# A change to a kernel

A Trainium2 kernel in Tile. Each change is traced through the code before it is run; then its result is given, and at the end why.

## The inputs

From the reference program:

~~~python
kernel_name = 'mk_prb_d2_jaxref_r8_89f004'
~~~

The reference program's inputs, by name, type and shape:

~~~text
L0_attn_x: float32 [2, 1024, 128]
L0_attn_bv_q: float32 [16, 8]
L0_attn_bv_k: float32 [16, 8]
L0_attn_bv_v: float32 [16, 8]
L0_ffn_gw: float32 [128, 32]
L0_ffn_gb: float32 [32]
L0_ffn_w1: float32 [32, 128, 64]
L0_ffn_b1: float32 [32, 64]
L0_ffn_w3: float32 [32, 128, 64]
L0_ffn_b3: float32 [32, 64]
L0_ffn_w2: float32 [32, 64, 128]
L0_ffn_b2: float32 [32, 128]
L0_ffn_sw1: float32 [128, 128]
L0_ffn_sb1: float32 [128]
L0_ffn_sw3: float32 [128, 128]
L0_ffn_sb3: float32 [128]
L0_ffn_sw2: float32 [128, 128]
L0_ffn_sb2: float32 [128]
L1_attn_pos_emb_k: float32 [256, 8]
L1_attn_Wq: float32 [128, 128]
L1_attn_Wk: float32 [128, 128]
L1_attn_Wv: float32 [128, 128]
L1_attn_Wproj: float32 [128, 128]
L1_ffn_gate_w: float32 [16, 128]
L1_ffn_gate_bias: float32 [16]
L1_ffn_gate_proj: float32 [16, 176, 128]
L1_ffn_up_proj: float32 [16, 176, 128]
L1_ffn_down_proj: float32 [16, 128, 176]
L1_ffn_shared_gate_w: float32 [352, 128]
L1_ffn_shared_up_w: float32 [352, 128]
L1_ffn_shared_down_w: float32 [128, 352]
~~~

## The kernel

This version passes the check below. Parts that the changes do not touch are left out, as marked.

~~~python
import math
from contextlib import ExitStack
from functools import partial
import concourse.bass as bass
import concourse.tile as tile
from concourse import mybir
from concourse.masks import make_identity
from concourse._compat import with_exitstack
F32 = mybir.dt.float32
I32 = mybir.dt.int32
AF = mybir.ActivationFunctionType
ALU = mybir.AluOpType
# ... lines 13 to 15 left out
P = 128
D = 128
B = 2
T = 1024
NT = T // P
TB = 512
NB = T // TB
H = 16
HD = D // H
NS = 4
NG = 4
EPS = 1e-5
BIG = 3.0e38
E0, I0, K0, G0, KG0 = 32, 64, 4, 8, 4
E1, I1, K1, G1, KG1 = 16, 176, 4, 4, 2
M0 = E0 * I0 // P
SH1 = 2 * I1
I1R = I1 - P
IU = I1 + I0
WX = IU + P + D
NBLK = (B * T * K1 + E1 * (P - 1)) // P
NTT = B * NT
NBLK0 = -(-((T * K0 + E0 * (P - 1)) // P) // 4) * 4
NQ0 = NBLK0 // 4
W = 512
NEAR = 3 * P
RAD = 128
@with_exitstack
def fused_layers_kernel(ctx: ExitStack, tc: tile.TileContext, a: dict, out: bass.AP):
    nc = tc.nc
    const = ctx.enter_context(tc.tile_pool(name="const", bufs=1))
    l1w = ctx.enter_context(tc.tile_pool(name="w1pool", bufs=1, side="right"))
    moe_pool = tc.tile_pool(name="moe", bufs=2, side="right")
# ... lines 49 to 71 stand in the diff
    def load(pool, name, shape, src=None):
        t = pool.tile(shape, F32, tag=name, name=name, bufs=1)
        nc.sync.dma_start(t, a[name] if src is None else src)
        return t
    def load_row(pool, name, n):
        return load(pool, name, [P, n], a[name].partition_broadcast(P))
    xs = [l0.tile([P, NT, D], F32, tag=f"x{b}", name=f"x{b}") for b in range(B)]
    for b, q in ((0, 0), (0, 1), (1, None)):
        t = slice(0, NT) if q is None else slice(4 * q, 4 * q + 4)
        nc.sync.dma_start(xs[b][:, t, :], a["x"][b].rearrange("(i p) d -> p i d", p=P)[:, t, :])
# ... lines 82 to 95 left out
    gate_w = load(l1w, "gate_w", [P, E1])
    gate_b = load_row(l1w, "gate_b", E1)
    sgw = load(moe, "sgw", [P, SH1])
    suw = load(moe, "suw", [P, SH1])
    sdw = moe.tile([P, 3, D], F32, tag="sdw", name="sdw", bufs=1)
# ... lines 101 to 115 left out
    def sign(src, name):
        pos_ = const.tile([P, 1], F32, tag=name + "p", name=name + "p")
        neg_ = const.tile([P, 1], F32, tag=name + "n", name=name + "n")
        sg = const.tile([P, 1], F32, tag=name + "s", name=name + "s")
# ... lines 120 to 138 left out
    for s in range(NS):
        rows = ident.rearrange("p (r c) -> p r c", r=NG)[:, :, aux[s]:aux[s] + 1]
        nc.vector.tensor_reduce(is_aux[:, s:s + 1], rows, AX.XY, ALU.add)
        nc.vector.tensor_copy(
            pick.rearrange("p (r s d) -> p r s d", r=NG, s=NS)[:, :, s, :],
            rows.to_broadcast([P, NG, HD]),
        )
    nc.vector.tensor_scalar(not_aux, is_aux, -1.0, 1.0, ALU.mult, ALU.add)
    k_add = const.tile([P, 2, NS], F32, tag="k_add", name="k_add")
    for i, col in enumerate((lo_col, hi_col)):
        nc.vector.tensor_scalar(k_add[:, i, :], not_aux, col, None, ALU.mult)
# ... lines 150 to 160 left out
    lower = l1w.tile([P, E1, E1], F32, tag="lower", name="lower")
    nc.gpsimd.memset(lower, 1.0)
    nc.gpsimd.affine_select(out=lower, in_=lower, pattern=[[1, E1], [-1, E1]], compare_op=ALU.is_ge,
# ... lines 164 to 166 left out
    block_no = l1w.tile([P, NBLK], F32, tag="block_no", name="block_no")
    nc.gpsimd.iota(block_no, [[1, NBLK]], base=0, channel_multiplier=0, allow_small_or_imprecise_dtypes=True)
    zeros = const.tile([P, D], F32, tag="zeros", name="zeros")
    nc.gpsimd.memset(zeros, 0.0)
    upto = l0.tile([E0, E0], F32, tag="upto", name="upto")
    nc.vector.tensor_add(upto, ahead[0:E0, 0:E0], ident[0:E0, 0:E0])
    before = l0.tile([E0, E0], F32, tag="before", name="before")
# ... lines 174 to 185 stand in the diff
        c = slice(tiles[0], tiles[-1] + 1)
        nc.vector.tensor_scalar(var[:, c], mv[:, c, 1], EPS, None, ALU.add)
        bits = t.bitcast(I32)[:, c]
        nc.vector.tensor_scalar(bits, var.bitcast(I32)[:, c], 1, None, ALU.arith_shift_right)
        nc.vector.tensor_scalar(rstd.bitcast(I32)[:, c], bits, -1.0, float(0x5F3759DF), ALU.mult, ALU.add)
        nc.vector.tensor_scalar(var[:, c], var[:, c], -0.5, None, ALU.mult)
        for _ in range(3):
# ... lines 193 to 198 stand in the diff
                ALU.subtract, ALU.mult,
            )
    def transpose_tokens(xn, xT, blocks=range(NB)):
        for q in blocks:
            ps = quads(small())
            for i in range(4):
                t = 4 * q + i
                nc.tensor.transpose(ps[:, i, :], xn[:, t * D:(t + 1) * D], ident)
            dst = quads(xT[:, q * TB:(q + 1) * TB])
            if q % 2:
                nc.scalar.copy(dst, ps)
# ... lines 210 to 213 left out
    def top_k(work, n_rows, n, k, pool, tag, each=None):
# ... lines 215 to 218 left out
        for j in range(k):
            yield
            nc.vector.tensor_reduce(best, work, AX.X, ALU.max)
            nc.vector.tensor_tensor(eq, work, spread(best, n), ALU.is_equal)
            nc.vector.tensor_tensor(eq, eq, order, ALU.mult)
            yield
# ... lines 225 to 250 left out
    def top_groups(sc, n, g, k, pool, tag, extra=0):
        v = sc.rearrange("p t (g m) -> p (t g) m", g=g)
# ... lines 253 to 258 left out
        yield
# ... lines 260 to 267 left out
        return (yield from top_k(gs, NT, g, k, pool, tag + "k"))
    def gate_logits(xT, w, n):
        ps = small()[:, 0:NT * n].rearrange("p (t n) -> p t n", n=n)
        for i in range(NT):
            nc.tensor.matmul(ps[:, i, :], xT[:, i * P:(i + 1) * P], w, start=True, stop=True)
        return ps
    def keep_rows(eng, dst, y, rows, first):
        if first:
            eng.tensor_scalar(dst, y, rows, None, ALU.mult)
        else:
            eng.scalar_tensor_tensor(dst, y, rows, dst, ALU.mult, ALU.add)
    units, opened, closed, last_exp = [], [], [0], {}
    later = []
    def ffn_block(parts, xT, yT, bias_mm, out_bias):
        held = {}
        for i, part in enumerate(parts):
# ... lines 284 to 306 stand in the diff
        h = opened[closed[0]]
        opened[closed[0]] = None
        closed[0] += 1
        if first:
            held["y"] = small() if last else psum["ffn"].tile([P, TB], F32, tag="ffn", name="ffn")
        y = held["y"]
        nc.tensor.matmul(y, w2m, h[0:m], start=first, stop=last and bias_mm is None)
        if last:
            yT = yT()
            if bias_mm is not None:
                nc.tensor.matmul(y, *bias_mm(), start=False, stop=True)
            if out_bias is not None:
                nc.vector.tensor_scalar(yT, y, out_bias, None, ALU.add)
            else:
                nc.scalar.copy(yT, y)
    slots_x = dram.tile([-(-NBLK // 4) * 4 * P, D], F32, tag="slots_x", name="slots_x")
    wx = dram.tile([E1 * P, WX], F32, tag="wx", name="wx")
    wd = dram.tile([E1 * P, D], F32, tag="wd", name="wd")
    slots_y = dram.tile([-(-NBLK // 4) * 4 * P, D], F32, tag="slots_y", name="slots_y")
# ... lines 326 to 328 left out
    xn0, xT0, cwT0 = {}, {}, {}
    U32 = mybir.dt.uint32
    def regroup0(i):
        by_row = wx0.rearrange("(e p) w -> p e w", p=P)
        if i < 2:
            nc.sync.dma_start(by_row[:, :, P + i * I0:P + (i + 1) * I0],
                              a[("w1", "w3")[i]].rearrange("p (e w) -> p e w", e=E0))
        else:
            lo, c = ((0, slice(0, P)), (I0, slice(2 * P, 3 * P)))[i - 2]
            nc.sync.dma_start(wx0.rearrange("(e p) w -> e p w", p=P)[:, lo:lo + I0, c],
                              a["w2"].rearrange("(e p) d -> e p d", p=I0))
            nc.sync.dma_start(by_row[I0 - lo:P - lo, :, c], zeros[0:I0].unsqueeze(1).to_broadcast([I0, E0, D]))
    def clear0(b, i):
        nc.sync.dma_start(slots0_x[b][8 * i * P:8 * (i + 1) * P, :].rearrange("(i p) d -> p i d", p=P),
                          zeros.unsqueeze(1).to_broadcast([P, 8, D]))
    def of_quad(slots, g):
        return slots[4 * g * P:4 * (g + 1) * P, :].rearrange("(p i) d -> p i d", p=P)
    def paced(d):
        tc.add_manual_dep(d.ins, last_exp["name"], mybir.DependencyInfo(
            mybir.DependencyClass.Sync, mybir.DependencyReason.SCHED_ONLY), reason="pace")
# ... lines 349 to 355 stand in the diff
        transpose_tokens(xn0[b], xT0[b], blocks)
    cw_of = {}
    def gate0(b):
        ps = gate_logits(xT0[b], gw, E0)
        sc = l0.tile([P, NT, E0], F32, tag="sc", name="sc")
        red = l0.tile([P, NT], F32, tag="red", name="red")
        work = l0.tile([P, NT, E0 + 4], F32, tag="work", name="work")
        nc.vector.tensor_tensor(sc, ps, gb.unsqueeze(1).to_broadcast([P, NT, E0]), ALU.add)
        nc.vector.tensor_reduce(red, sc, AX.X, ALU.max)
        nc.vector.tensor_tensor(sc, sc, spread(red, E0), ALU.subtract)
        nc.scalar.activation(sc, sc, AF.Exp)
        yield
        nc.vector.tensor_reduce(red, sc, AX.X, ALU.add)
        nc.vector.reciprocal(red, red)
        nc.vector.tensor_tensor(sc, sc, spread(red, E0), ALU.mult)
        yield
        gs = yield from top_groups(sc, E0, G0, KG0, l0, "g0", 4)
# ... lines 373 to 375 left out
        yield from replaced4(gs, best, drop)
        keep, less = (l0.tile([P, NT, G0], F32, tag=n, name=n) for n in ("keep", "less"))
        nc.vector.tensor_scalar(keep, drop[:, :, 0:G0], GONE, None, ALU.is_equal)
        nc.vector.tensor_scalar(less, keep, -1.0, BIG, ALU.add, ALU.mult)
        wide = [P, NT, G0, E0 // G0]
        s4, w4 = (t.rearrange("p t (g m) -> p t g m", g=G0) for t in (sc, work[:, :, 0:E0]))
        nc.vector.tensor_tensor(w4, s4, keep.unsqueeze(3).to_broadcast(wide), ALU.mult)
        nc.vector.tensor_tensor(w4, w4, less.unsqueeze(3).to_broadcast(wide), ALU.add)
        yield
        index = l0.tile([P, NT, 8], U32, tag="index0", name="index0")
        which = l0.tile([P, NT, K0], F32, tag="which0", name="which0")
        for t in range(NT):
            nc.vector.max(best[:, t, :], work[:, t, 0:E0])
            nc.vector.max_index(index[:, t, :], best[:, t, :], work[:, t, 0:E0])
            if t % 4 == 3:
                yield
        nc.vector.tensor_copy(which, index[:, :, 0:K0])
        nc.vector.tensor_copy(share0[b], best[:, :, 0:K0])
        for j in range(K0):
            nc.vector.tensor_tensor(chosen0[j], number.unsqueeze(1).to_broadcast([P, NT, E0]),
                                    spread(which[:, :, j], E0), ALU.is_equal)
            if j % 2:
                yield
        nc.vector.tensor_add(some0, chosen0[0], chosen0[1])
        nc.vector.tensor_add(some0, some0, chosen0[2])
        yield
        nc.vector.tensor_add(some0, some0, chosen0[3])
        cw = cw_of[b] = l0.tile([P, NT, E0], F32, tag=f"cw{b}", name="cw")
        nc.vector.tensor_mul(cw, some0, sc)
    chosen0 = [l0.tile([P, NT, E0], F32, tag=f"chosen0{j}", name=f"chosen0{j}") for j in range(K0)]
    some0 = l0.tile([P, NT, E0], F32, tag="some0", name="some0")
    share0, slot0 = ([moe.tile([P, NT, K0], dt, tag=f"{n}{b}", name=n, bufs=1) for b in range(B)]
# ... lines 408 to 411 left out
    def turned_biases():
        t = l0.tile([M0, 2, P], F32, tag="b13", name="b13")
        ps = quads(small())
        for i, bias in enumerate((b1, b3)):
            nc.tensor.transpose(ps[0:M0, i, :], bias, ident)
        nc.vector.tensor_copy(t, ps[0:M0, 0:2, :])
        b13.append(t)
    counted, hot = {}, {}
    def weights_turned0(b, q):
        cwT0[b, q] = l0.tile([E0, TB], F32, tag="cwT", name="cwT")
        ps = quads(small())
        for i in range(4):
            nc.tensor.transpose(ps[0:E0, i, :], cw_of[b][:, 4 * q + i, :], ident)
        nc.vector.tensor_copy(quads(cwT0[b, q]), ps[0:E0])
    def sort0(b):
        ps = psum["ffn"].tile([P, TB], F32, tag="ffn", name="counts")
        n_at = NT * E0
        at = ps[:, 0:n_at]
        some = some0.rearrange("p t e -> p (t e)")
        col = l0.tile([E0, 2], F32, tag="sort_col", name="sort_col")
        full = l0.tile([E0, NT], F32, tag="sort_full", name="sort_full")
        n_blk = l0.tile([E0, 1], F32, tag="sort_blk", name="sort_blk")
        wide = l0.tile([E0, P], F32, tag="work", name="sort_wide")
        past = l0.tile([E0, NBLK0], F32, tag="sc", name="sort_past")
        for t in range(NT):
            nc.tensor.matmul(ps[0:E0, n_at:n_at + 1], some0[:, t, :], ones[:, 0:1], start=(t == 0), stop=(t == NT - 1))
        nc.tensor.matmul(at, ahead, some, start=True, stop=False, skip_group_check=True)
# ... lines 439 to 443 left out
        nc.vector.tensor_reduce(n_blk, full, AX.X, ALU.add)
        nc.vector.tensor_scalar(wide, ones[0:E0, :], n_blk, None, ALU.mult)
        yield
# ... lines 447 to 452 left out
        yield
        nc.tensor.matmul(ps[:, n_at + 8:n_at + 8 + NBLK0], ones[0:E0, :], past, start=True, stop=True)
        slot = l0.tile([P, NT, K0], F32, tag="slot0f", name="slot0f")
        for j in range(K0):
            nc.vector.tensor_mul(some, chosen0[j].rearrange("p t e -> p (t e)"), at)
            nc.vector.tensor_reduce(slot[:, :, j], some0, AX.X, ALU.add)
            if j % 2:
                yield
# ... lines 461 to 468 left out
        row = l0.tile([P, NBLK0], F32, tag="row0f", name="row0f")
# ... lines 470 to 474 left out
    def biased0(b):
        ps = small()
        for m in range(2):
            for h in range(2):
                for i in range(2):
                    nc.tensor.matmul(
                        ps[I0 * h:I0 * (h + 1), m * NBLK0 // 2:(m + 1) * NBLK0 // 2], b13[0][:, m, I0 * i:I0 * (i + 1)],
# ... lines 482 to 485 left out
    def scatter0(b, i):
        t, j = i // K0, i % K0
        d = nc.gpsimd.indirect_dma_start(
            slots0_x[b][:, :], bass.IndirectOffsetOnAxis(ap=slot0[b][:, t, j:j + 1], axis=0),
            xn0[b][:, t * D:(t + 1) * D], None
        )
        tc.declare_no_dep(d.ins, group=f"scatters0{b}", reason="every choice has a slot of its own")
# ... lines 493 to 495 left out
    quad_w, quad_x, quad_xT, quad_h = {}, {}, {}, {}
    def fetch0(b, g):
        w = l0.tile([P, 4, 2 * P], F32, tag="bw0", name="bw0", bufs=5)
        _, rows = nc.values_load_multi_w_load_instructions(
            row0[b][0:1, 4 * g:4 * g + 4], engines=[mybir.EngineType.SP], min_val=0, max_val=(E0 - 1) * P,
            skip_runtime_bounds_check_because="no more than the last expert's by the minimum above",
        )
        x = l0.tile([P, 4, P], F32, tag="bx0", name="bx0", bufs=3)
# ... lines 504 to 507 left out
        for k, row in enumerate(rows):
            nc.sync.dma_start(w[:, k, :], wx0[bass.ds(row, P), k % 2 * P:(k % 2 + 2) * P])
        quad_w[b, g], quad_x[b, g] = w, x
    def turn0(b, g):
        ps = quads(small())
# ... lines 513 to 519 stand in the diff
        w, xT = quad_w[b, g], quad_xT.pop((b, g))
        for j in range(2):
            for m in range(2):
                for h in range(2):
                    c = (1 - h) * P + m * I0
                    nc.tensor.matmul(ps[I0 * h:I0 * (h + 1), m, j, :], w[:, 2 * j + h, c:c + I0],
                                     xT[:, 2 * j + h, :], start=True, stop=True)
        sg, quad_h[b, g] = (moe.tile([P, 2, P], F32, tag="h", name=n, bufs=4) for n in ("bsg0", "bh0"))
        for j in range(2):
            ba, bb = (bias0[b][:, m, 2 * g + j:2 * g + j + 1] for m in range(2))
            e = nc.scalar.activation(sg[:, j, :], ps[:, 0, j, :], AF.Sigmoid, bias=ba)
            last_exp["name"] = e.ins.name
            nc.vector.scalar_tensor_tensor(sg[:, j, :], ps[:, 0, j, :], ba, sg[:, j, :], ALU.add, ALU.mult)
            nc.vector.scalar_tensor_tensor(quad_h[b, g][:, j, :], ps[:, 1, j, :], bb, sg[:, j, :], ALU.add, ALU.mult)
    def outputs0(b, g):
        ps = small()
        w, h = quad_w.pop((b, g)).rearrange("p i c -> p (i c)"), quad_h.pop((b, g))
        for j in range(2):
# ... lines 538 to 551 stand in the diff
        paced(d)
        fetched0[b, i] = y
    def gathered0(b, i):
        t, j = i // K0, i % K0
        x = (x2s[b] if (b, t // 4) in merged else xs[b])[:, t, :]
        nc.vector.scalar_tensor_tensor(x, fetched0.pop((b, i)), share0[b][:, t, j:j + 1], x, ALU.mult, ALU.add)
    def blocks0(b):
        parts = [(P, sw1, sw3, sw2, sb1, sb3)]
        def output(q):
            yT0[b, q] = moe.tile([P, TB], F32, tag="yT0", name="yT")
            return yT0[b, q]
        for q in range(NB):
# ... lines 564 to 569 stand in the diff
        b, s, q, kt = steps0[i]
        if kt == 0:
# ... lines 572 to 589 stand in the diff
                out=at[:, :, off:off + P], in_=at[:, :, off:off + P], pattern=[[0, NG], [1, P]],
                compare_op=ALU.is_ge, fill=0.0, base=0, channel_multiplier=-1,
            )
        at_of[i] = at
    def values0(i):
        b, s, q, kt = steps0[i]
        off = max(0, kt * P - q * TB)
        last = 4 * (q + 1) - 1
        if kt == 0:
            y_of[b, s, q] = acc()
        y, at = y_of[b, s, q], at_of.pop(i)
        for r in range(NG):
            nc.tensor.matmul(
                y[32 * r:32 * r + 32, off:TB], xn0[b][:, kt * P + 32 * r:kt * P + 32 * r + 32],
                at[:, r, off:TB], start=(kt == 0), stop=(kt == last),
            )
        if kt == last:
            if s == q == 0:
                attn0[b] = l0.tile([P, T], F32, tag="attn", name="attn")
            keep_rows(nc.vector, attn0[b][:, q * TB:(q + 1) * TB], y, msv[:, s:s + 1], s == 0)
    def added0(b, blocks=range(NB)):
        for q in blocks:
            nc.gpsimd.tensor_add(yT0[b, q], yT0[b, q], attn0[b][:, q * TB:(q + 1) * TB])
    def merged0(b, blocks):
        if b not in x2s:
            x2s[b] = const.tile([P, NT, D], F32, tag=f"x2{b}", name=f"x2{b}")
        for q in blocks:
            ps = quads(small())
            for i in range(4):
# ... lines 619 to 628 stand in the diff
        transpose_tokens(xn1[b], xT1[b], blocks)
    chosen = [l1w.tile([P, NTT, E1], F32, tag=f"chosen{j}", name=f"chosen{j}") for j in range(K1)]
    share = l1w.tile([P, NTT, K1], F32, tag="share", name="share")
    def gate1(b):
        ps = gate_logits(xT1[b], gate_w, E1)
        sc = l1w.tile([P, NT, E1], F32, tag="sc", name="sc1")
        sf = l1w.tile([P, NT, E1], F32, tag="sf", name="sf1")
        red = l1w.tile([P, NT], F32, tag="red", name="red1")
        nc.scalar.activation(sc, ps, AF.Sigmoid)
        nc.vector.tensor_tensor(sf, sc, gate_b.unsqueeze(1).to_broadcast([P, NT, E1]), ALU.add)
        keep = yield from top_groups(sf, E1, G1, KG1, l1w, "g1")
        wide = [P, NT * G1, E1 // G1]
        kw = keep.rearrange("p t g -> p (t g)").unsqueeze(2).to_broadcast(wide)
        s4 = sf.rearrange("p t (g m) -> p (t g) m", g=G1)
        nc.vector.tensor_tensor(s4, s4, kw, ALU.mult)
        mine = slice(b * NT, (b + 1) * NT)
        yield from top_k(sf, NT, E1, K1, l1w, "e1", [t[:, mine, :] for t in chosen])
        for j in range(K1):
            nc.vector.tensor_mul(sf, chosen[j][:, mine, :], sc)
            nc.vector.tensor_reduce(share[:, mine, j], sf, AX.X, ALU.add)
            yield
        nc.vector.tensor_reduce(red, share[:, mine, :], AX.X, ALU.add)
        nc.vector.tensor_scalar(red, red, 1e-20, None, ALU.add)
        nc.vector.reciprocal(red, red)
        nc.vector.tensor_tensor(share[:, mine, :], share[:, mine, :], spread(red, K1), ALU.mult)
    slot_of = l1w.tile([P, NTT, K1], U32, tag="slot_of", name="slot_of")
    weight_row = l1w.tile([1, NBLK], U32, tag="weight_row", name="weight_row")
    def sort1():
        wide = [P, NTT, E1]
        some = l1w.tile(wide, F32, tag="some", name="some")
        at = l1w.tile(wide, F32, tag="at", name="at1")
        count = l1w.tile([P, 4, E1], F32, tag="count", name="count")
        n_tok, n_blk, start_, end_ = (count[:, i, :] for i in range(4))
        slot = l1w.tile([P, NTT, K1], F32, tag="slot", name="slot")
# ... lines 663 to 667 left out
        ps = small()
# ... lines 669 to 702 left out
        row = l1w.tile([P, NBLK], F32, tag="row", name="row")
# ... lines 704 to 719 left out
    def regroup(i):
        by_row = wx.rearrange("(e p) w -> p e w", p=P)
        down = a["dproj"].rearrange("(e i) d -> e i d", i=I1)
        gate, up = (a[n].rearrange("p (e w) -> p e w", e=E1) for n in ("gproj", "uproj"))
        if i == 0:
            nc.sync.dma_start(by_row[:, :, 0:I1], gate)
        elif i == 1:
            nc.sync.dma_start(by_row[:, :, I1:IU], up[:, :, I1 - I0:])
            nc.sync.dma_start(by_row[:, :, IU:IU + P], up[:, :, 0:P])
        elif i == 2:
            nc.sync.dma_start(wx.rearrange("(e p) w -> e p w", p=P)[:, :, IU + P:], down[:, 0:P, :])
        else:
            nc.sync.dma_start(wd.rearrange("(e p) d -> e p d", p=P)[:, 0:I1R, :], down[:, P:, :])
    scatters, fetched = [], {}
    def scatter(i):
        t, j = i // K1, i % K1
        x = xn1[t // NT][:, (t % NT) * D:(t % NT + 1) * D]
        d = nc.gpsimd.indirect_dma_start(
            slots_x[:, :], bass.IndirectOffsetOnAxis(ap=slot_of[:, t, j:j + 1], axis=0), x, None
        )
        tc.declare_no_dep(d.ins, group="scatters", reason="every choice has a slot of its own")
# ... lines 741 to 743 left out
    def gather(i):
        t, j = i // K1, i % K1
        y = pools["late"].tile([P, D], F32, tag="got", name="got", bufs=6)
        d = nc.gpsimd.indirect_dma_start(
            y, None, slots_y[:, :], bass.IndirectOffsetOnAxis(ap=slot_of[:, t, j:j + 1], axis=0)
# ... lines 749 to 751 left out
    def gathered(i):
        t, j = i // K1, i % K1
        x = x2s[t // NT][:, t % NT, :]
        y = fetched.pop(i)
        nc.gpsimd.tensor_scalar(y, y, share[:, t, j:j + 1], None, ALU.mult)
        nc.gpsimd.tensor_add(x, x, y)
        if t < NT and j == K1 - 1 and t % 4 == 3:
            result(0, t // 4)
    def result(b, q):
# ... lines 761 to 774 stand in the diff
                held[k // 2] = const.tile([P, T], F32, tag=("xn10", "xn11", "xT10", "xT11")[k // 2], name="blockw")
            t = held[k // 2]
        else:
# ... lines 778 to 794 stand in the diff
        if g < 2:
            t = quads(pools["late"].tile([P, TB], F32, tag=("x0", "yu")[g], name="bx"))
        else:
            t = quads(held["p"][0][:, T + TB * (g % 2):T + TB * (g % 2 + 1)])
# ... lines 799 to 802 left out
        block_x[g] = t
    def turn_x(g):
        if 4 * g >= NBLK:
            return
        ps = quads(small())
        x = block_x.pop(g)
        for i in range(4):
            nc.tensor.transpose(ps[:, i, :], x[:, i, :], ident)
        t = quads(held["p"][1][:, T + TB * (g % 2):T + TB * (g % 2 + 1)])
        nc.scalar.copy(t, ps)
        block_xT[g] = t
    def hidden(j):
        n = min(2, NBLK - 2 * j)
# ... lines 816 to 822 stand in the diff
        h = pools["late"].tile([P, 2, P], F32, tag="bh", name="bh", bufs=3)[:, 0:n, :]
        c = RING * P + 2 * P * (j % 4)
        h2 = held["rel"][:, c:c + 2 * P].rearrange("p (k c) -> p k c", c=P)[:, 0:n, :]
        g2, u2 = slice(0, I1R), slice(I0, I0 + I1R)
        nc.scalar.activation(h, ps[:, 0:n, :], AF.Sigmoid)
        nc.scalar.activation(h2[g2], ps2[g2], AF.Sigmoid)
        nc.vector.tensor_mul(h, ps[:, 0:n, :], h)
# ... lines 830 to 836 stand in the diff
            i = 2 * j + k
# ... lines 838 to 857 stand in the diff
            if j >= 2:
# ... lines 859 to 864 stand in the diff
    yT1 = {}
    def folded1(b, q):
        ps = quads(small())
        for i in range(4):
            nc.tensor.transpose(ps[:, i, :], yT1[b, q][:, i * P:(i + 1) * P], ident)
        x = x2s[b][:, 4 * q:4 * q + 4, :]
        nc.vector.tensor_add(x, x, ps)
    def blocks1(b, blocks=range(NB)):
# ... lines 873 to 876 left out
        def output(q):
            yT1[b, q] = moe.tile([P, TB], F32, tag="yT", name="yT")
# ... lines 879 to 889 left out
    def opened1():
        pools["l1"] = ctx.enter_context(tc.tile_pool(name="l1", bufs=1))
# ... lines 892 to 896 left out
                negmax[s, i] = t
    def bounce_rows(i):
        t = dram.tile([NG, P, W], F32, tag=f"bounce{i}", name=f"bounce{i}")
        for r in range(NG):
# ... lines 901 to 910 stand in the diff
        qf = early.tile([P, T], F32, tag="qf", name="qf")
        kf = early.tile([P, T], F32, tag="kf", name="kf")
        v = early.tile([P, NT, D], F32, tag="vf", name="vf")
        for q in range(NB):
            c = slice(q * TB, (q + 1) * TB)
            ps = small()
            nc.tensor.matmul(ps, wq, xT1[b][:, c], start=True, stop=True)
            nc.scalar.mul(qf[:, c], ps, 1.0 / math.sqrt(HD))
            ps = small()
            nc.tensor.matmul(ps, wk, xT1[b][:, c], start=True, stop=True)
            nc.scalar.copy(kf[:, c], ps)
            ps = quads(small())
# ... lines 923 to 925 left out
            nc.scalar.copy(v[:, 4 * q:4 * q + 4, :], ps)
        full[b] = qf, kf, v
    def queries(b, s):
        qs = early.tile([P, T], F32, tag="qs", name="qs", bufs=2)
        nc.vector.tensor_scalar(qs, full[b][0], mask[:, s:s + 1], None, ALU.mult)
        head[b, s] = (qs,)
    def operands(b, s):
        l1 = pools["l1"]
        _, kf, v = full[b]
        ks = []
        for i, name in enumerate(("kls", "khs")):
            t = l1.tile([P, T], F32, tag=name, name=name, bufs=2)
            nc.gpsimd.tensor_scalar(t, kf, not_aux[:, s:s + 1], k_add[:, i, s:s + 1], ALU.mult, ALU.add)
            ks.append(t)
        vs = l1.tile([P, NT, D], F32, tag="vs", name="vs", bufs=2)
        nc.gpsimd.tensor_copy(vs, v)
        ones = vs.rearrange("p t (r c) -> p t r c", r=NG)[:, :, :, aux[s]:aux[s] + 1]
# ... lines 943 to 945 left out
    def by_position(n, pair):
        b, s, q = groups[n]
        qs = head[b, s][0]
        ps = [t.rearrange("p (j w) -> p j w", j=2) for t in four_banks()]
# ... lines 950 to 954 left out
        rel = early.tile([P, 2 * NG * NEAR], F32, tag="rel", name="rel")
        rel = rel.rearrange("p (j r w) -> p j r w", j=2, r=NG)
# ... lines 957 to 984 left out
    def scan(n, i, half):
        b, s, q = groups[n]
        l1 = pools["l1"]
        qs, kl, kh, _ = head[b, s]
        qt = 4 * q + i
        ps = four_banks()
# ... lines 991 to 1025 left out
        ps = small()
# ... lines 1027 to 1033 left out
    def scores(n, kt):
        b, s, q = groups[n]
        _, kl, kh, _ = head[b, s]
        ps = [small() for _ in range(NG)]
# ... lines 1038 to 1078 left out
        for dst, rows in zip(attn[b], (mask, is_aux)):
# ... lines 1080 to 1089 left out
    def project(b, q):
        y = attn[b][0]
        ps = quads(small())
# ... lines 1093 to 1095 left out
        x = x2s[b][:, 4 * q:4 * q + 4, :]
# ... lines 1097 to 1102 left out
    for n, (b, s, q) in enumerate(groups):
        t0 = 8 * n - LEAD
        if q == 0:
            if s == 0:
                at_step(t0 - 8, projections, b)
            at_step(t0 - 7, queries, b, s)
# ... lines 1109 to 1111 left out
    N_ATT = len(steps0)
    extra = {}
    def at(c, f, *args, slot=0):
        extra.setdefault((c, slot), []).append((f, args))
    def one_part(gen):
        next(gen, None)
    MID, END = 1, 2
    FIRST, LAST = range(NT // 2), range(NT // 2, NT)
    def every(c0, gen, per):
        for n in range(24):
            at(c0 + int(n / per), one_part, gen, slot=MID)
# ... lines 1123 to 1201 stand in the diff
    for n, pair in ((0, 0), (0, 1), (1, 0)):
        at(N_ATT + 3, near_by, n, pair)
    at(N_ATT + 3, cleared1)
    SCAN = N_ATT + 5
    for m in range(LEAD):
        at(SCAN + m, scan, m // 8, m % 8 // 2, m % 2, slot=END)
    at(SCAN + 1, turned1, 1, (1,), slot=MID)
    at(SCAN + 2, blocks1, 1, (1,))
    at(SCAN + 2, by_position, 1, 1, slot=MID)
    for i in range(3):
        at(SCAN + 3 + 2 * i, open_unit, nc.gpsimd, slot=MID)
        at(SCAN + 5 + 2 * i, close_unit, slot=END)
    at(SCAN + 6, queries, 0, 1)
    at(SCAN + 6, operands, 0, 1)
    at(SCAN + 8, augment, 0, slot=MID)
    def events(c, slot):
        for f, args in extra.get((c, slot), ()):
            f(*args)
    with tc.manual_schedule(engines={mybir.EngineType.PE}):
        for c in range(max(extra)[0] + 1):
            events(c, 0)
# ... lines 1223 to 1230 stand in the diff
                if entry[0] < 0:
                    later.remove(entry)
                    entry[1](*entry[2])
        for _, f, args in later:
# ... lines 1235 to 1241 stand in the diff
    left, right, whole = slice(0, TB // 2), slice(TB // 2, TB), slice(0, TB)
    def is_near(t):
        if t >= N_STEPS:
            return False
        q = groups[t // 8][2]
        return any(abs(4 * q + i - t % 8) <= 1 for i in range(4))
    SORT, SCATTER, EXPERTS = 1, 33, 8 * len(groups) // B + 3
    aside = {}
    def beside(t, f, *args):
        aside.setdefault(t, []).append((f, args))
    def routing():
        yield from gate1(1)
        yield from sort1()
    route = routing()
    def route_on(last=False):
        for _ in route:
            if not last:
                return
    for t in range(SORT, SCATTER - 1):
        for i in range(1 + (t % 4 == 0)):
            beside(t, route_on)
    beside(SCATTER - 1, route_on, True)
    for i in range(NTT * K1):
# ... lines 1265 to 1274 stand in the diff
            if t == EXPERTS:
                values((t - 1) // 8, (t - 1) % 8, whole)
                experts()
            before = begin.get(t, ())
            for f, args in before:
                if f is not positions:
# ... lines 1281 to 1283 left out
            n, kt = (t - 1) // 8, (t - 1) % 8
            halved = 0 < kt and t != EXPERTS and t + 1 < N_STEPS and not is_near(t + 1) and not before
            if t and t != EXPERTS:
                values(n, kt, left if halved else whole)
# ... lines 1288 to 1290 left out
            if halved:
                values(n, kt, right)
            for f, args in before:
                if f is positions:
# ... lines 1295 to 1311 left out
def kernel(**inputs):
# ... lines 1313 to 1352 left out
    for name, v in laid.items():
        v = np.ascontiguousarray(v)
        arrays[f"in_{name}_dram"] = v
        args[name] = nc.dram_tensor(
# ... lines 1357 to 1363 left out
~~~

## The check

Each version is built for the chip and then run in the instruction-level simulator with its race detector on. The run must end, and the outputs must be finite and agree with the reference within bounds. A version can fail by a data race, a semaphore race, a deadlock, NaN or inf, wrong values, a read of memory that it has not written, or a refusal by the build. The simulator fills memory that was never written with NaN and refuses most reads of bytes that still belong to an earlier tile. Tile gives a tile its slot at its first write; tiles of one tag take their slots in the order in which the code first writes them, while other ready work may be reordered; a deadlock over slots is found when the kernel is built.

## Change 1, to the kernel above

~~~diff
--- before.py
+++ after.py
@@ -49,23 +49,19 @@
     moe = moe_pool.__enter__()
     dram = ctx.enter_context(tc.tile_pool(name="dram", bufs=1, space=DRAM))
     psum = {}
-    def psum_pools(n_big, n_acc, n_ffn, n_sm):
+    def psum_pools(n_acc, n_ffn, n_sm):
         held = ExitStack()
-        for name, n in (("big", n_big), ("acc", n_acc), ("ffn", n_ffn), ("sm", n_sm)):
+        for name, n in (("acc", n_acc), ("ffn", n_ffn), ("sm", n_sm)):
             if n:
                 psum[name] = held.enter_context(tc.tile_pool(name=f"ps_{name}{n_sm}", bufs=n, space=PSUM))
         return held
-    def big():
-        return psum["big"].tile([P, 2, TB], F32, tag="big", name="big")
     def acc():
         return psum["acc"].tile([P, TB], F32, tag="acc", name="acc")
     def small():
-        if "sm" not in psum:
-            return big()[:, 0, :]
         return psum["sm"].tile([P, TB], F32, tag="sm", name="sm")
     def quads(t):
         return t.rearrange("p (i c) -> p i c", c=P)
-    banks = psum_pools(3, 1, 1, 0)
+    banks = psum_pools(1, 1, 6)
     early = ctx.enter_context(tc.tile_pool(name="early", bufs=1))
     l0_pool = tc.tile_pool(name="l0", bufs=1)
     l0 = l0_pool.__enter__()
@@ -174,12 +170,13 @@
     nc.vector.tensor_scalar(before, ahead[0:E0, 0:E0], float(P), None, ALU.mult)
     twice = l0.tile([M0, 2], F32, tag="twice", name="twice")
     nc.gpsimd.iota(twice, [[1, 2]], base=0, channel_multiplier=2, allow_small_or_imprecise_dtypes=True)
-    def layernorm(x, xn, pool, tiles=range(NT)):
+    def layernorm(x, xn, pool, tiles):
         st = pool.tile([P, NT, 6], F32, tag="ln_st", name="ln_st")
         mv = pool.tile([P, NT, 2], F32, tag="ln_mv", name="ln_mv")
         for i in tiles:
             nc.vector.bn_stats(st[:, i, :], x[:, i, :])
             nc.vector.bn_aggr(mv[:, i, :], st[:, i, :])
+        yield
         var = pool.tile([P, NT], F32, tag="ln_var", name="ln_var")
         t = pool.tile([P, NT], F32, tag="ln_t", name="ln_t")
         rstd = pool.tile([P, NT], F32, tag="ln_rstd", name="ln_rstd")
@@ -193,6 +190,7 @@
             nc.vector.tensor_mul(t[:, c], rstd[:, c], rstd[:, c])
             nc.vector.tensor_mul(t[:, c], t[:, c], var[:, c])
             nc.vector.scalar_tensor_tensor(rstd[:, c], t[:, c], 1.5, rstd[:, c], ALU.add, ALU.mult)
+        yield
         for i in tiles:
             nc.vector.tensor_scalar(
                 xn[:, i * D:(i + 1) * D], x[:, i, :], mv[:, i, 0:1], rstd[:, i:i + 1],
@@ -284,23 +282,23 @@
             units.append((part, xT, held, i == 0, i == len(parts) - 1, yT, bias_mm, out_bias))
     def open_unit(weigh=nc.gpsimd):
         (m, wa, wb, w2m, ba, bb), xT = units[len(opened)][:2]
-        hh = big()
-        nc.tensor.matmul(hh[0:m, 0, :], wa, xT, start=True, stop=True)
-        nc.tensor.matmul(hh[0:m, 1, :], wb, xT, start=True, stop=True)
+        ga, up = small()[0:m], small()[0:m]
+        nc.tensor.matmul(ga, wa, xT, start=True, stop=True)
+        nc.tensor.matmul(up, wb, xT, start=True, stop=True)
         sg = moe.tile([P, TB], F32, tag="sg", name="sg")
         t = moe.tile([P, TB], F32, tag="t", name="t")
         h = moe.tile([P, TB], F32, tag="h", name="h", bufs=4)
         if ba is None:
-            e = nc.scalar.activation(sg[0:m], hh[0:m, 0, :], AF.Sigmoid)
+            e = nc.scalar.activation(sg[0:m], ga, AF.Sigmoid)
             last_exp["name"] = e.ins.name
             if weigh is nc.gpsimd:
-                nc.scalar.copy(t[0:m], hh[0:m, 1, :])
-            nc.vector.tensor_mul(sg[0:m], hh[0:m, 0, :], sg[0:m])
-            weigh.tensor_mul(h[0:m], t[0:m] if weigh is nc.gpsimd else hh[0:m, 1, :], sg[0:m])
+                nc.scalar.copy(t[0:m], up)
+            nc.vector.tensor_mul(sg[0:m], ga, sg[0:m])
+            weigh.tensor_mul(h[0:m], t[0:m] if weigh is nc.gpsimd else up, sg[0:m])
         else:
-            nc.scalar.activation(sg[0:m], hh[0:m, 0, :], AF.Sigmoid, bias=ba)
-            nc.vector.scalar_tensor_tensor(t[0:m], hh[0:m, 0, :], ba, sg[0:m], ALU.add, ALU.mult)
-            nc.vector.scalar_tensor_tensor(h[0:m], hh[0:m, 1, :], bb, t[0:m], ALU.add, ALU.mult)
+            nc.scalar.activation(sg[0:m], ga, AF.Sigmoid, bias=ba)
+            nc.vector.scalar_tensor_tensor(t[0:m], ga, ba, sg[0:m], ALU.add, ALU.mult)
+            nc.vector.scalar_tensor_tensor(h[0:m], up, bb, t[0:m], ALU.add, ALU.mult)
         opened.append(h)
     def close_unit():
         (m, _, _, w2m, _, _), _, held, first, last, yT, bias_mm, out_bias = units[closed[0]]
@@ -349,7 +347,7 @@
     def normed0(b, tiles):
         if b not in xn0:
             xn0[b] = l0.tile([P, T], F32, tag=f"xn{b}", name=f"xn{b}")
-        layernorm(xs[b], xn0[b], l0, tiles)
+        yield from layernorm(xs[b], xn0[b], l0, tiles)
     def turned0(b, blocks):
         if b not in xT0:
             xT0[b] = l0.tile([P, T], F32, tag=f"xT{b}", name=f"xT{b}")
@@ -513,7 +511,7 @@
         x = quad_x.pop((b, g))
         for i in range(4):
             nc.tensor.transpose(ps[:, i, :], x[:, i, :], ident)
-        quad_xT[b, g] = moe.tile([P, 4, P], F32, tag="sg", name="bxT0")
+        quad_xT[b, g] = moe.tile([P, 4, P], F32, tag=("sg", "t")[g // 2 % 2], name="bxT0")
         nc.vector.tensor_copy(quad_xT[b, g], ps)
     def hidden0(b, g):
         ps = psum["ffn"].tile([P, TB], F32, tag="ffn", name="hidden").rearrange("p (m j c) -> p m j c", m=2, j=2)
@@ -538,14 +536,14 @@
             both = w[:, 4 * P * j:4 * P * (j + 1)].rearrange("p (k c) -> p k c", c=P)[:, 0:4:3, :]
             nc.tensor.matmul(ps[:, 2 * P * j:2 * P * (j + 1)].rearrange("p (k c) -> p k c", c=P), h[:, j, :], both,
                              start=True, stop=True)
-        y = moe.tile([P, 4, P], F32, tag="cb", name="by0", bufs=3)
+        y = moe.tile([P, 4, P], F32, tag="cb", name="by0", bufs=2)
         nc.scalar.copy(y, quads(ps))
         nc.sync.dma_start(of_quad(slots0_y[b], g), y)
     x2s, xT1, xn1 = {}, {}, {}
     fetched0, merged = {}, set()
     def gather0(b, i):
         t, j = i // K0, i % K0
-        y = moe.tile([P, D], F32, tag="got0", name="got0", bufs=6)
+        y = moe.tile([P, D], F32, tag="got0", name="got0", bufs=9)
         d = nc.gpsimd.indirect_dma_start(
             y, None, slots0_y[b][:, :], bass.IndirectOffsetOnAxis(ap=slot0[b][:, t, j:j + 1], axis=0)
         )
@@ -564,6 +562,7 @@
             ffn_block(parts, xT0[b][:, q * TB:(q + 1) * TB], partial(output, q),
                       lambda q=q: (b2, cwT0.pop((b, q))), sb2)
     attn0, yT0, masked, y_of, at_of = {}, {}, {}, {}, {}
+    LAG2 = 72
     steps0 = [(b, s, q, kt) for b in range(B) for q in range(NB) for s in range(NS)
               for kt in range(4 * (q + 1))]
     def scores0(i):
@@ -572,18 +571,20 @@
             masked[b, s] = l0.tile([P, TB], F32, tag="qm", name="qm", bufs=2)
             nc.vector.tensor_scalar(masked[b, s], xT0[b][:, q * TB:(q + 1) * TB], mqk[:, s:s + 1], None, ALU.mult)
         off = max(0, kt * P - q * TB)
-        halves = [big(), big()]
-        for r in (2, 3, 0, 1):
+        ps = four_banks()
+        for r in range(NG):
             g = slice(32 * r, 32 * r + 32)
             nc.tensor.matmul(
-                halves[r // 2][:, r % 2, off:TB], xT0[b][g, kt * P:(kt + 1) * P],
+                ps[r][:, off:TB], xT0[b][g, kt * P:(kt + 1) * P],
                 masked[b, s][g, off:TB], start=True, stop=True,
             )
-        at = l0.tile([P, NG, TB], F32, tag="at", name="at", bufs=2)
-        for j, sc in enumerate(halves):
-            e = nc.scalar.activation(
-                at[:, 2 * j:2 * j + 2, off:TB], sc[:, :, off:TB], AF.Sigmoid, scale=4.0 / math.sqrt(HD)
-            )
+        if i < LAG2 and i % 3 == 2:
+            at = early.tile([P, 2 * NG * NEAR], F32, tag="rel", name="at")[:, 0:NG * TB]
+            at = at.rearrange("p (r c) -> p r c", r=NG)
+        else:
+            at = l0.tile([P, NG, TB], F32, tag="at", name="at", bufs=2)
+        for r in range(NG):
+            e = nc.scalar.activation(at[:, r, off:TB], ps[r][:, off:TB], AF.Sigmoid, scale=4.0 / math.sqrt(HD))
         last_exp["name"] = e.ins.name
         if kt * P >= q * TB:
             nc.gpsimd.affine_select(
@@ -619,10 +620,10 @@
                 nc.tensor.transpose(ps[:, i, :], yT0[b, q][:, i * P:(i + 1) * P], ident)
             nc.vector.tensor_add(x2s[b][:, 4 * q:4 * q + 4, :], xs[b][:, 4 * q:4 * q + 4, :], ps)
             merged.add((b, q))
-    def normed1(b, tiles=range(NT)):
+    def normed1(b, tiles):
         if b not in xn1:
             xn1[b] = const.tile([P, T], F32, tag=f"xn1{b}", name="xn1")
-        layernorm(x2s[b], xn1[b], moe, tiles)
+        yield from layernorm(x2s[b], xn1[b], moe, tiles)
     def turned1(b, blocks=range(NB)):
         if b not in xT1:
             xT1[b] = const.tile([P, T], F32, tag=f"xT1{b}", name=f"xT1{b}")
@@ -761,14 +762,19 @@
         (nc.sync if b else nc.gpsimd).dma_start(out[b, q * TB:(q + 1) * TB, :].rearrange("(i p) d -> p i d", p=P),
                           x2s[b][:, 4 * q:4 * q + 4, :])
     held = {}
-    block_w, block_x, block_xT, block_h, block_y, first_row = {}, {}, {}, {}, {}, {}
+    block_w, block_d, block_x, block_xT, block_h, block_y, first_row, first_down = ({} for _ in range(8))
     RING = 12
     N_PAIRS = -(-NBLK // 2)
+    def rows_at(i):
+        n = min(4, NBLK - i)
+        _, rows = nc.values_load_multi_w_load_instructions(
+            weight_row[0:1, i:i + n], engines=[mybir.EngineType.SP], min_val=0, max_val=(E1 - 1) * P,
+            skip_runtime_bounds_check_because="no more than the last expert's by the minimum above",
+        )
+        return dict(zip(range(i, i + n), rows))
     def fetch_w(i):
         if i >= NBLK:
             return
-        if i == 0:
-            held["rel"] = early.tile([P, 2 * NG * NEAR], F32, tag="rel", name="room")
         k = i % RING
         if k < 8:
             if k % 2 == 0:
@@ -778,17 +784,18 @@
             t = held["p"][k // 2 % 2]
         t = t[:, k % 2 * WX:(k % 2 + 1) * WX]
         if i % 4 == 0:
-            n = min(4, NBLK - i)
-            _, rows = nc.values_load_multi_w_load_instructions(
-                weight_row[0:1, i:i + n], engines=[mybir.EngineType.SP], min_val=0, max_val=(E1 - 1) * P,
-                skip_runtime_bounds_check_because="no more than the last expert's by the minimum above",
-            )
-            first_row.update(zip(range(i, i + n), rows))
-        row = first_row.pop(i)
-        nc.sync.dma_start(t, wx[bass.ds(row, P), :])
-        rest = held["rel"][I0:I0 + I1R, k * P:(k + 1) * P]
-        nc.sync.dma_start(rest, wd[bass.ds(row, I1R), :])
-        block_w[i] = t, rest
+            first_row.update(rows_at(i))
+        nc.sync.dma_start(t, wx[bass.ds(first_row.pop(i), P), :])
+        block_w[i] = t
+    def fetch_d(i):
+        if i >= NBLK:
+            return
+        k = i % RING
+        if i % 4 == 0:
+            first_down.update(rows_at(i))
+        rest = held["rel"][:, k * P:(k + 1) * P]
+        nc.sync.dma_start(rest[I0:I0 + I1R], wd[bass.ds(first_down.pop(i), I1R), :])
+        block_d[i] = rest
     def fetch_x(g):
         if 4 * g >= NBLK:
             return
@@ -816,7 +823,7 @@
         ps, ps2 = quads(small()), quads(small())[:, 0:n, :]
         for k in range(n):
             i = 2 * j + k
-            w, xT = block_w[i][0], block_xT[i // 4][:, i % 4, :]
+            w, xT = block_w[i], block_xT[i // 4][:, i % 4, :]
             for m in range(2):
                 nc.tensor.matmul(ps[:, 2 * m + k, :], w[:, m * IU:m * IU + P], xT, start=True, stop=True)
             nc.tensor.matmul(ps2[0:I0 + I1R, k, :], w[:, P:IU], xT, start=True, stop=True)
@@ -830,7 +837,7 @@
         nc.vector.tensor_mul(h, ps[:, 2:2 + n, :], h)
         nc.vector.tensor_mul(h2[u2], ps2[g2], h2[g2])
         nc.vector.tensor_mul(h2[u2], ps2[u2], h2[u2])
-        block_h[j] = h, h2[u2]
+        block_h[j] = h, h2
     def outputs(j):
         h, h2 = block_h.pop(j)
         for k in range(min(2, NBLK - 2 * j)):
@@ -838,20 +845,25 @@
             g = i // 4
             if i % 4 == 0:
                 block_y[g] = quads(small())
-            ps, (w, rest) = block_y[g][:, i % 4, :], block_w.pop(i)
+            ps, w = block_y[g][:, i % 4, :], block_w.pop(i)
             nc.tensor.matmul(ps, h[:, k, :], w[:, IU + P:], start=True, stop=False)
-            nc.tensor.matmul(ps, h2[:, k, :], rest, start=False, stop=True)
+            nc.tensor.matmul(ps, h2[:, k, :], block_d.pop(i), start=False, stop=True)
         if i % 4 == 3 or i == NBLK - 1:
             n = i % 4 + 1
             t = quads(pools["late"].tile([P, TB], F32, tag="yu", name="by"))
             nc.scalar.copy(t[:, 0:n, :], block_y[g][:, 0:n, :])
             nc.sync.dma_start(of_four(slots_y, g)[:, 0:n, :], t[:, 0:n, :])
+    def clear_room():
+        held["rel"] = early.tile([P, 2 * NG * NEAR], F32, tag="rel", name="room")
+        nc.gpsimd.memset(held["rel"], 0.0)
     def experts():
         held["p"] = [pools["late"].tile([P, NG * TB], F32, tag="p", name="room", bufs=2) for _ in range(2)]
         turn_x(0)
         fetch_x(2)
         for i in range(8, RING):
             fetch_w(i)
+        for i in range(RING):
+            fetch_d(i)
         for j in range(N_PAIRS + 2):
             if j < N_PAIRS:
                 hidden(j)
@@ -859,6 +871,7 @@
                 outputs(j - 2)
                 for k in range(2):
                     fetch_w(2 * (j - 2) + RING + k)
+                    fetch_d(2 * (j - 2) + RING + k)
             if j % 2 == 0:
                 turn_x(j // 2 + 1)
                 fetch_x(j // 2 + 3)
@@ -901,10 +914,7 @@
             nc.sync.dma_start(t[r, :, 0:P - 1], zeros[:, 0:P - 1])
         bounces.append(t)
     def four_banks():
-        if "sm" in psum:
-            return [small() for _ in range(NG)]
-        pairs = [big(), big()]
-        return [pairs[r // 2][:, r % 2, :] for r in range(NG)]
+        return [small() for _ in range(NG)]
     def rows_of(r):
         return slice(32 * r, 32 * r + 32)
     def projections(b):
@@ -1123,79 +1133,85 @@
     def way0(b, gate, per, sort, scatter, rate, quads_at, back, back_rate):
         every(gate, gate0(b), per)
         order = sort0(b)
-        for c in (sort, sort + 2, sort + 3, sort + 4, sort + 4, sort + 5):
+        for c in (sort, sort + 1, sort + 2, sort + 3, sort + 3, sort + 4):
             at(c, one_part, order, slot=MID)
-        at(sort + 7, biased0, b, slot=END)
+        at(sort + 6, biased0, b, slot=END)
         for i in range(NT * K0):
             at(scatter + int(i / rate), scatter0, b, i, slot=END)
             at(back + int(i / back_rate), gather0, b, i, slot=END)
-            at(back + 2 + int(i / back_rate), gathered0, b, i, slot=END)
+            at(back + 3 + int(i / back_rate), gathered0, b, i, slot=END)
         for g in range(NQ0):
             c = quads_at + g
             at(c, hidden0, b, g, slot=MID)
             at(c + 1, outputs0, b, g, slot=END)
-            at(c - 1, turn0, b, g, slot=END)
+            at(c - 2, turn0, b, g, slot=END)
         for g in range(NQ0):
             at(quads_at + g - 4, fetch0, b, g, slot=END)
-    at(0, normed0, 0, FIRST)
+    def norm(c, gen):
+        for i in range(3):
+            at(c + i, one_part, gen, slot=MID)
+    def whole(gen):
+        for _ in gen:
+            pass
+    at(0, whole, normed0(0, FIRST))
     at(0, turned0, 0, (0,))
-    at(1, normed0, 0, LAST)
-    at(5, turned0, 0, (1,), slot=END)
+    norm(1, normed0(0, LAST))
+    at(6, turned0, 0, (1,), slot=END)
     for b in range(B):
         for i in range(NBLK0 // 8):
-            at(1 + 9 * b, clear0, b, i)
+            at(1 + 13 * b, clear0, b, i)
     for i in range(4):
         at(2 + 2 * i, regroup0, i)
-    at(20, turned_biases, slot=MID)
-    FILL = 47
-    QUADS = FILL, FILL + NQ0
-    BACK = FILL + NQ0 + 1, FILL + 2 * NQ0 + 2
-    way0(0, 7, 1.25, 20, 25, 1.75, QUADS[0], BACK[0], 2.5)
-    at(26, normed0, 1, FIRST)
-    at(28, normed0, 1, LAST)
-    at(29, turned0, 1, (0,), slot=END)
-    at(30, turned0, 1, (1,), slot=END)
-    way0(1, 31, 1.5, 41, 46, 2.5, QUADS[1], BACK[1], 2.5)
-    at(40, blocks0, 0)
-    at(56, blocks0, 1)
-    for i, c in enumerate((43, 45, 66, 82)):
+    at(17, turned_biases, slot=MID)
+    QUADS = 44, 44 + NQ0
+    BACK = 62, 78
+    way0(0, 7, 1.5, 18, 22, 1.75, QUADS[0], BACK[0], 2.5)
+    norm(23, normed0(1, FIRST))
+    norm(26, normed0(1, LAST))
+    at(28, turned0, 1, (0,), slot=END)
+    at(29, turned0, 1, (1,), slot=END)
+    way0(1, 31, 1.4, 42, 46, 3, QUADS[1], BACK[1], 2.7)
+    at(30, blocks0, 0)
+    at(70, blocks0, 1)
+    for i, c in enumerate((35, 38, 76, 78)):
         at(c, weights_turned0, i // 2, i % 2, slot=END)
         at(c, open_unit, nc.vector, slot=MID)
         at(c + 2, close_unit, slot=END)
     for q in range(NB):
-        at(49 + q, added0, 0, (q,))
-        at(50 + q, merged0, 0, (q,), slot=END)
-    at(69, added0, 1, (0,))
-    at(70, merged0, 1, (0,), slot=END)
-    X2 = BACK[0] + 14
-    at(X2 + 1, normed1, 0, FIRST)
-    at(X2 + 3, normed1, 0, LAST)
-    at(X2 + 5, turned1, 0)
-    every(X2 + 6, gate1(0), 1.5)
+        at(50 + q, added0, 0, (q,))
+        at(51 + q, merged0, 0, (q,), slot=END)
+    at(80, added0, 1, (0,))
+    at(81, merged0, 1, (0,), slot=END)
+    norm(78, normed1(0, FIRST))
+    norm(81, normed1(0, LAST))
+    at(82, turned1, 0, (0,))
+    at(85, turned1, 0, (1,))
+    at(83, blocks1, 0, (0,))
+    at(86, blocks1, 0, (1,))
+    every(86, gate1(0), 1.5)
     for i in range(N_BOUNCE):
-        at(14 + i, bounce_rows, i)
+        at(16 + i, bounce_rows, i)
     for i in range(-(-NBLK // 4)):
         at(52 + i, clear, i)
     for i in range(4):
         at(60 + 4 * i, regroup, i)
-    at(X2 + 5, projections, 0, slot=MID)
-    at(X2 + 5, blocks1, 0)
+    at(86, projections, 0, slot=MID)
     for i in range(5):
-        c = X2 + 6 + 2 * i
+        c = 85 + 2 * i
         at(c, open_unit, nc.vector, slot=MID)
         at(c + 2, close_unit, slot=END)
-    at(X2 + 6, queries, 0, 0, slot=END)
+    at(87, queries, 0, 0, slot=END)
     for i in range(3):
-        at(X2 + 8 + 3 * i, by_position, i // 2, i % 2, slot=END)
-    at(BACK[1] + 9, normed1, 1, FIRST)
-    at(BACK[1] + 12, turned1, 1, (0,), slot=END)
-    at(BACK[1] + 13, blocks1, 1, (0,))
+        at(88 + 3 * i, by_position, i // 2, i % 2, slot=END)
+    norm(88, normed1(1, FIRST))
+    at(92, turned1, 1, (0,), slot=END)
+    at(93, blocks1, 1, (0,))
     at(N_ATT + 1, added0, 1, (1,))
     for i in range(4):
         at(N_ATT + 1 + i, open_unit, nc.vector, slot=MID)
         at(N_ATT + 2 + i, close_unit, slot=END)
     at(N_ATT + 2, merged0, 1, (1,), slot=END)
-    at(N_ATT + 3, normed1, 1, LAST)
+    at(N_ATT + 3, whole, normed1(1, LAST))
     at(N_ATT + 3, lambda: l0_pool.__exit__(None, None, None))
     at(N_ATT + 3, opened1)
     at(N_ATT + 3, operands, 0, 0)
@@ -1223,8 +1239,9 @@
             if c < N_ATT:
                 scores0(c)
             events(c, MID)
-            if 0 < c <= N_ATT:
-                values0(c - 1)
+            for i in (c - 2, c - 1):
+                if 0 <= i < N_ATT and (i < LAG2) == (i == c - 2):
+                    values0(i)
             events(c, END)
             for entry in list(later):
                 entry[0] -= 1
@@ -1235,7 +1252,7 @@
             f(*args)
     moe_pool.__exit__(None, None, None)
     banks.close()
-    banks = psum_pools(0, 1, 0, 7)
+    banks = psum_pools(1, 0, 7)
     ctx.callback(banks.close)
     pools["late"] = ctx.enter_context(tc.tile_pool(name="late", bufs=1, side="right"))
     N_STEPS = 8 * len(groups)
@@ -1265,10 +1282,13 @@
         beside(SCATTER + i // 2, scatter, i)
         beside(EXPERTS + 1 + 3 * i // 4, gather, i)
         beside(EXPERTS + 4 + 3 * i // 4, gathered, i)
-    for i in range(8):
+    for i in range(4):
+        beside(EXPERTS - 2, fetch_w, i)
+    beside(EXPERTS - 2, fetch_x, 0)
+    beside(EXPERTS - 1, clear_room)
+    beside(EXPERTS - 1, fetch_x, 1)
+    for i in range(4, 8):
         beside(EXPERTS - 1, fetch_w, i)
-    for g in range(2):
-        beside(EXPERTS - 1, fetch_x, g)
     with tc.manual_schedule(engines={mybir.EngineType.PE}):
         near_by(1, 1)
         for t in range(N_STEPS + 1):
~~~

### Trace

1. The diff, hunk by hunk.
   - `psum_pools` loses "big". Banks become acc 1, ffn 1, sm 6 instead of three two-bank tiles plus 1 plus 1.
   - `layernorm` becomes a generator with two yields.
   - `open_unit` takes two `small()` banks.
   - `normed0` becomes a generator.
   - `turn0` alternates tags "sg" and "t".
   - "cb" goes from 3 to 2 bufs, "got0" from 6 to 9.
   - `LAG2 = 72` is added; `scores0` uses four banks and every third `at` in early tag "rel".
   - `normed1` becomes a generator.
   - Expert fetches split into `fetch_w` and `fetch_d`. `outputs` contracts over all partitions of `h2` and `rest`, and `clear_room` zeroes the room.
   - `four_banks` is simplified.
   - The step table moves: sort offsets, biased0, turn0, gathered0, QUADS, BACK, norms, blocks, projections.
   - The value loop gets a lag of 2, then 1.
   - Late pools stay acc 1, sm 7.
   - The expert prefetch is spread over two steps.

2. PSUM space. Early is 1 + 1 + 6 = 8 banks; late is 1 + 7 = 8. Each tile is [P, 512] F32, 2 KiB, one bank. The Trainium skill's page on PSUM gives 8 banks, so both fit. In the late phase nothing is to take `psum["ffn"]`. The second call has n_ffn 0, as before, so the ffn users must all finish in the early phase in both versions.

3. Generators left unconsumed? `norm` calls `one_part` three times: two yields make three segments, which covers the last `tensor_scalar` loop. `whole` drains the others. A later assignment `left, right, whole = slice(...)` rebinds `whole` in the enclosing function, but the deferred events hold the function object already, and the schedule runs before that line. Closed.

4. The lag. At c = 72 the loop tries i = 70 (True == True, runs) and i = 71 (True == False, skipped). At c = 73, i = 71 runs and i = 72 (False == False) runs. At c = 74, i = 72 is skipped and i = 73 runs. N_ATT is 2 x 4 x (4 + 8) = 96, and i = 95 runs at c = 96. Each step gets its values once.

5. Slots for `at`. Steps with i % 3 of 0 or 1 use the two l0 slots; i % 3 == 2 uses "rel". `scores0(3)` needs the slot of step 0, whose values were issued at c = 2. `scores0(5)` needs rel from step 2, whose values came at c = 4. At the switch, step 74 takes the slot of step 72, with values at c = 73. The final rel `at` is i = 71, read at c = 73; `by_position` begins at 88. No circle here. The view is 2048 of 3072 floats, in bounds.

6. Expert room. `clear_room` writes all 3072 floats before `fetch_d`, which starts in `experts()`. `rest` spans 12 x 128 = 1536 floats; `h2` spans 1536 to 2560. Rows 64 to 111 of `rest` hold weights and the remaining rows hold the memset zeros. Rows of `h2` outside the two written ranges are zero too, and rows 0 to 47 are finite sigmoids times zero. The wider contraction adds nothing and reads only written bytes.

7. Tag "ffn", one slot. Its early users are `sort0` ("counts"), `hidden0` ("hidden") and the units of `close_unit` in blocks of more than one part. How long does "counts" live? `sort0` allocates `ps = psum["ffn"].tile(... name="counts")`, and its first segment has PE write `ps[0:E0, n_at:n_at + 1]` and `at`. Printed afterwards are a yield after `wide`, another yield, then `nc.tensor.matmul(ps[:, n_at + 8:n_at + 8 + NBLK0], ones[0:E0, :], past, ...)`, then the loop over K0 reading `at`, with yields at j = 1 and j = 3. So at least two yields stand between the first write and that later PE write.

8. The step numbers for b = 0. `sort` = 18, with calls at 18, 19, 20, 21, 21, 22. The first `hidden0(0, 0)` is at 44. No overlap.

9. The step numbers for b = 1. `way0(1, 31, 1.4, 42, 46, 3, QUADS[1], ...)` gives calls at 42, 43, 44, 45, 45, 46, all in slot MID. NBLK0 is ceil(63 / 4) x 4 = 64, so NQ0 = 16, and `QUADS = 44, 44 + NQ0`. `hidden0(0, g)` therefore runs at 44 to 59 in MID. The old table had calls at 41, 43, 44, 45, 45, 46 and QUADS[0] = 47, so the counts tile was finished before the first hidden tile. That separation is gone.

10. Does the overlap close a circle? PE is under `tc.manual_schedule(engines={mybir.EngineType.PE})`, so PE instructions keep code order. Call 1 at c = 42 writes counts. The late `ps[:, n_at + 8:...]` matmul is in the third segment at the earliest, thus at c = 44 or later; six calls suggest one more yield in the left-out lines, putting it at 45. For the early case, the order inside (44, MID) matters: `way0(0, ...)` registers `hidden0(0, 0)` before `way0(1, ...)` registers its sort calls, so `events` runs `hidden0` first. Either way, PE meets the first matmul of `hidden0(0, 0)` before the remaining counts matmul.

11. The waits. That `hidden0` matmul is the first write of a new ffn tile, so it needs the only ffn slot. The slot is freed after every access of counts, including the later PE matmul and Vector's reads of `at` in the K0 loop. The matmul is behind `hidden0` in PE's fixed order. Hidden waits for the counts release, the release waits for the counts matmul, and that waits for hidden. Could another slot serve? `psum_pools(1, 1, 6)` gives n_ffn = 1. Could the left-out lines end the tile early? The printed matmul after them still names `ps`, and the printed loop still names `at`, a slice of it.

12. Remaining places. `turn0` at c - 2 in alternating tags of two slots, and `gathered0` three steps after its gather at 2.5 per step with nine slots: at most about eight fetches outstanding, which fits. `at` scores take four of six sm banks and are read by Scalar at once. SBUF growth from "got0" is 3 x 512 bytes against 2048 bytes freed from "cb".

13. Weighing. The masking lag, the zeroed room and the bank totals hold up. The ffn slot circle between `sort0(1)` and `hidden0(0, 0)` at step 44 does not depend on timing, because PE order is fixed and the tag has one slot. It would be found when the kernel is built, before any value is computed. The forecast is a deadlock over the ffn slot.

Verdict before the run: it deadlocks (chance of passing: 8 in 100).

### Result

The version deadlocked.

~~~text
DeadlockException: Deadlock detected!
Tile bw0_1908 (needed by I-1920, InstDMACopy from kernel.py::507) is waiting for a slot of tag 'bw0' (without tag= or offset=, a tile's tag is its name) of pool 'l0' (bufs=5); all of that tag's slots are held by bw0_1610, bw0_1649, bw0_1716, bw0_1767, bw0_1831.
Tile qm_2392 (needed by I-2393, InstTensorScalarPtr from kernel.py::572) is waiting for a slot of tag 'qm' (without tag= or offset=, a tile's tag is its name) of pool 'l0' (bufs=2); all of that tag's slots are held by qm_1588, qm_2076.
Tile bx0_1918 (needed by I-1919, InstDMACopy from kernel.py::502) is waiting for a slot of tag 'bx0' (without tag= or offset=, a tile's tag is its name) of pool 'l0' (bufs=3); all of that tag's slots are held by bx0_1726, bx0_1777, bx0_1841.
Tile hidden_1797 (needed by I-1798, InstMatmult from kernel.py::523) is waiting for a slot of tag 'ffn' of pool 'ps_ffn6' (bufs=1); all of that tag's slots are held by counts_1678.
If the tiles on a line above must be live at the same time, raise bufs= for their tag or give some of them another tag.
  line 1380, in kernel: with tile.TileContext(nc) as tc:
~~~

## Trying a fix

Steps 9 to 11 found this: hidden_1797, the first matmul of hidden0(0, 0) at step 44, waits for the one slot of ps_ffn6, held by counts_1678 of sort0(1). The bw0, bx0 and qm lines follow from it. The counts need a bank outside "ffn".

~~~diff
--- before.py
+++ after.py
@@ -423,5 +423,5 @@
         nc.vector.tensor_copy(quads(cwT0[b, q]), ps[0:E0])
     def sort0(b):
-        ps = psum["ffn"].tile([P, TB], F32, tag="ffn", name="counts")
+        ps = small()
         n_at = NT * E0
         at = ps[:, 0:n_at]
~~~

The counts tile now holds one of six sm banks, so hidden0 waits only for earlier hidden tiles. During sort0 five banks remain: scores0 takes four, and turn0, outputs0 and the transposes take one at a time. The open_unit calls at 35, 38, 76 and 78 lie outside both sorts. The bank total stays eight. What remains is a left-out small() held across a yield, or a second fault in the moved table. Chance of passing: 77 in 100.

The patched version passed the check.

The run confirms that a counts tile in the `sm` tag ends the deadlock and that this check finds no second fault; the patched version was not run on a chip. The patch cures the fault for the check. It gives up one of six `sm` banks during both sorts, although sort 0, over at step 22, could have kept `ffn`. A later `QUADS`, with `BACK` moved to match, is another place to mend; it was not run.

## Why change 1 failed

The rule that decides the case: a tile takes its slot at its first write and gives it up only after its last access, and PE keeps code order under `tc.manual_schedule`. Before the change `ffn` had one slot too, but the second sort's last call was at 46 and `hidden0` began at 47. That gap was the protection.

On a chip. The build stops while the instructions are being ordered, so no program exists and nothing reaches a chip.

The trace in hindsight. The trace's forecast was right, and steps 9 to 11 decided it.

Step 12 is false in "at 2.5 per step with nine slots: at most about eight": batch 1 gathers at 2.7, and its first three steps issue 3 + 3 + 3 = 9, which still fits.

Step 10's "putting it at 45" guessed at a yield in left-out lines; step 44 suffices. The result settles step 11's doubt whether the tile could end early: it was still held.

To carry over. When a change moves entries in a step table or shrinks a gap between users of one tag, list the first write and last access of each tile, with the order inside a shared step. Where a tile must wait for an earlier one's slot, check that no instruction on which the earlier tile's release depends stands behind the waiting first write in an engine's fixed order. With one slot, that earlier tile is the one just before.
